# A change to a kernel

A Trainium2 kernel in Tile. Each change is traced through the code before it is run; then its result is given, and at the end why.

## The inputs

From the reference program:

~~~python
kernel_name = 'mk_gnn_preln_d1_gnn_r8_4f5d5f'
~~~

The reference program's inputs, by name, type and shape:

~~~text
x: float32 [12500, 128]
src: int32 [400000]
dst: int32 [400000]
edge_attr_32: float32 [400000, 32]
L0_gnn_W_l: float32 [128, 128]
L0_gnn_W_r: float32 [128, 128]
L0_gnn_W_e: float32 [32, 128]
L0_gnn_att: float32 [8, 16]
L0_gnn_bias: float32 [128]
L0_gnn_ln1_g: float32 [128]
L0_gnn_ln1_b: float32 [128]
L0_gnn_ln2_g: float32 [128]
L0_gnn_ln2_b: float32 [128]
L0_gnn_W1: float32 [128, 256]
L0_gnn_b1: float32 [256]
L0_gnn_W2: float32 [256, 128]
L0_gnn_b2: float32 [128]
~~~

## The kernel

This version passes the check below. Parts that the changes do not touch are left out, as marked.

~~~python
from contextlib import ExitStack
import numpy as np
import concourse.bacc as bacc
import concourse.bass as bass
import concourse.tile as tile
from concourse import mybir
from concourse._compat import with_exitstack
from concourse.bass import ds
from concourse.bass_utils import run_bass_kernel_spmd
from concourse.masks import make_identity
F32 = mybir.dt.float32
BF16 = mybir.dt.bfloat16
# ... lines 13 to 17 left out
PSUM = bass.MemoryType.PSUM
P = 128
H = 8
C = P // H
DE = 32
K = 4
CE = K * P
GT = 7
LO = 32
SLOPE = 0.2
EPS = 1e-5
FAR = 1e30
NO_NODE = 1 << 20
KU = 2
U = KU * P
UP = 2
QP = 4
RU = 16
OR = 3
OW = 172
OS = 176
PW = OR * OS
CLEARED = 4
CLEAR = 4
NB = 8
RING = 30
IDX = 4
W = 32
KN = 24
GW = UP * U + 2
WN = P - DE
QU = QP * UP
XW = P
SX = P + 2 * H
GN = 4
NQ = 16
# ... lines 54 to 60 stand in the diff
RAW_SHIFT = 8
RAW_STEPS = 12
BUSY = 5
LEAD = 2
KEPT = 7
BIG = 2.0**100
CAP = 2.0**120
def row_bcast(ap, n):
    return bass.AP(tensor=ap.tensor, offset=ap.offset, ap=[[0, P], [1, n]])
def column(ap):
    return bass.AP(tensor=ap.tensor, offset=ap.offset, ap=[[1, P], [1, 1]])
def norm_scale(nc, pool, stats, n):
    rstd = pool.tile([P, n], F32, name="rstd")
    nc.vector.tensor_scalar(rstd, stats[:, :, 1], EPS, None, op0=OP.add)
    nc.scalar.activation(rstd, rstd, AF.Sqrt)
    nc.vector.reciprocal(rstd, rstd)
    nmr = pool.tile([P, n], F32, name="nmr")
    nc.vector.scalar_tensor_tensor(nmr, stats[:, :, 0], -1.0, rstd, op0=OP.mult, op1=OP.mult)
    return rstd, nmr
def node_stats(nc, pool, x, n):
    stats = pool.tile([P, n, 2], F32, name="stats")
    for t in range(n):
        s6 = pool.tile([P, 6], F32, name="s6")
        nc.vector.bn_stats(s6, x[:, t, :])
        nc.vector.bn_aggr(stats[:, t, :], s6)
    return stats
def iota(nc, out, pattern, base=0, mult=0):
    nc.gpsimd.iota(out, pattern=pattern, base=base, channel_multiplier=mult, allow_small_or_imprecise_dtypes=True)
def node_groups(nt):
    last = GN - 1
    first = (nt - last) % GN
    at = ([0] if first else []) + list(range(first, nt, GN))
    return [(t, n - t) for t, n in zip(at, at[1:] + [nt])]
def edges_per_node(nt, n_edges):
    return -(-n_edges // (nt * P))
def done_after(nt, n_edges):
    return [-(-(t + n) * P * edges_per_node(nt, n_edges) // U) + SPARE for t, n in node_groups(nt)]
def xr_round(t0, nt, n_edges):
    first = (t0 * P - WN) * edges_per_node(nt, n_edges) // U - SPARE
    return first // QU * QP - WAHEAD - XR_STEPS - 1
def raw_pairs(nt, n_edges):
    n_pr = -(-n_edges // (UP * U))
    at = [xr_round(t, nt, n_edges) + XR_STEPS + 1 for t in range(GN, nt, GN)]
    at = at[:-1] + [r + RAW_SHIFT for r in at[:RAW_MORE]]
    return [(r + RAW_STEPS + AHEAD + 1, r) for r in at if r + RAW_STEPS + AHEAD + 2 < n_pr]
def heads_of(nc, pool, out, att_c, fh):
    nc.vector.tensor_scalar(fh, fh, 0.0, None, op0=OP.is_equal)
    of = pool.tile([P, H], F32, name="of")
    nc.vector.tensor_reduce(of, fh, AX.X, OP.max)
    nc.vector.tensor_scalar(out, of, att_c, None, op0=OP.mult)
# ... lines 111 to 134 left out
):
    nc = tc.nc
    NT = x.shape[0] // P
    NCH = dst.shape[0] // CE
# ... lines 139 to 142 left out
    NUE = -(-n_edges // U)
    NU = -(-NUE // (UP * QP)) * UP * QP
    RP = -(-NU // RU)
# ... lines 146 to 150 left out
    dram = ctx.enter_context(tc.tile_pool(name="dram", bufs=1, space=bass.MemoryType.DRAM))
# ... lines 152 to 155 left out
    dc_dram = dram.tile([RP * RU // UP * PW], BF16, name="dc_dram")
    g_dram = dram.tile([RP * RU // UP * GW], BF16, name="g_dram")
    raw = [{"c": c, "i": i, "round": r, "n": UP * KU} for i, (c, r) in enumerate(raw_pairs(NT, n_edges))]
    raw_dram = dram.tile([len(raw), P, UP * KU, P], F32, name="raw_dram")
    late_dram = dram.tile([len(raw), P, UP * KU, XW], F32, name="late_dram")
# ... lines 161 to 164 left out
    idx_sb = keep.tile([P, IDX, NB * K], I32, name="idx_sb")
    NQU = NU // QU
    at_sb = keep.tile([1, NQU + BEHIND, 1 + QP], I32, name="at_sb")
# ... lines 168 to 185 left out
    zneg = const.tile([P, (NB - 1) * H + P], F32, name="zneg")
# ... lines 187 to 193 left out
    rng = pre.enter_context(tc.tile_pool(name="rng", bufs=1))
# ... lines 195 to 211 left out
    def load_consts():
        for i, v in enumerate((ln2_g, ln2_b, None, b1[0:P], b1[P : 2 * P])):
            if v is not None:
                nc.sync.dma_start(cols[:, 2 + i : 3 + i], column(v))
        nc.sync.dma_start(att_c, bass.AP(tensor=att.tensor, offset=att.offset, ap=[[1, C], [C, H], [1, 1]]))
        nc.sync.dma_start(we_sb, bass.AP(tensor=w_e.tensor, offset=w_e.offset, ap=[[P, DE], [0, QP], [1, P]]))
# ... lines 218 to 239 left out
    first_sb = build.tile([1, NU // UP], I32, name="first_sb")
    src_raw = build.tile([P, len(raw), UP * KU], I32, name="src_raw")
    src_first = build.tile([P, UP * KU], I32, name="src_first")
    def load_first():
        nc.scalar.dma_start(
            src_first,
            bass.AP(tensor=src.tensor, offset=src.offset + raw[0]["c"] * UP * KU, ap=[[NCH * K, P], [1, UP * KU]]),
        )
    def load_raw():
        step = GN * P * edges_per_node(NT, n_edges) // (UP * U)
        for part in (raw[: len(raw) - RAW_MORE], raw[len(raw) - RAW_MORE :]):
            assert all(d["c"] == part[0]["c"] + i * step for i, d in enumerate(part))
            i = part[0]["i"]
            nc.sync.dma_start(
                src_raw[:, i : i + len(part), :],
                bass.AP(
                    tensor=src.tensor, offset=src.offset + part[0]["c"] * UP * KU,
                    ap=[[NCH * K, P], [step * UP * KU, len(part)], [1, UP * KU]],
# ... lines 258 to 261 left out
    def raw_lead(d):
        d["rows"] = build.tile([P, UP * KU], I32, name=f"lead{d['i']}")
        nc.vector.tensor_copy(d["rows"], src_raw[:, d["i"], :])
    def raw_gather(d):
        d["x"] = node.tile([P, UP * KU, P], F32, name="raw", bufs=12)
        for j in range(d["n"]):
            nc.gpsimd.indirect_dma_start(
# ... lines 269 to 271 left out
                in_offset=bass.IndirectOffsetOnAxis(ap=d["rows"][:, j : j + 1], axis=0),
# ... lines 273 to 278 left out
    def load_dst():
# ... lines 280 to 282 left out
        if RP > 1:
            over = min(EP + U + 1, NCH * CE - (RP - 2) * EP)
            whole = (RP - 1) // NQ * NQ
            for a, b in ((0, whole), (whole, RP - 1)):
                if a < b:
                    nc.sync.dma_start(
                        dc[a:b, 0:EP],
                        bass.AP(tensor=dst.tensor, offset=dst.offset + a * EP, ap=[[EP, b - a], [1, EP]]),
                    )
            nc.sync.dma_start(
                dc[RP - 2 : RP - 1, EP:over],
                bass.AP(tensor=dst.tensor, offset=dst.offset + (RP - 1) * EP, ap=[[0, 1], [1, over - EP]]),
            )
            if RP > 2:
                nc.sync.dma_start(
                    dc[0 : RP - 2, EP : EP + U + 1],
                    bass.AP(tensor=dst.tensor, offset=dst.offset + EP, ap=[[EP, RP - 2], [1, U + 1]]),
                )
        nc.sync.dma_start(dc[RP - 1 : RP, 0:rest], dst[(RP - 1) * EP :].rearrange("(o e) -> o e", o=1))
    def weights():
# ... lines 303 to 306 left out
        nc.vector.tensor_scalar(wl_c, wl_sb.rearrange("p (h c) -> p c h", c=C), g1_c, None, op0=OP.mult)
# ... lines 308 to 322 left out
    def edge_constants():
        of = build.tile([P, H], F32, name="of")
        first = firsts[0:1, 0 : NU // UP]
        nc.vector.memset(at_sb[:, 0:BEHIND, 1:], 0.0)
        nc.vector.memset(at_sb[:, NQU:, 0], 0.0)
        nc.vector.tensor_scalar(at_sb[:, 0:NQU, 0], first[:, 0 : NU // UP : QP], float(P * 4), None, op0=OP.mult)
        nc.vector.tensor_scalar(
            at_sb[:, BEHIND:, 1:], first.rearrange("p (q c) -> p q c", c=QP), float(SX * 4), None, op0=OP.mult
# ... lines 331 to 343 left out
        nc.vector.tensor_scalar(zneg[:, (NB - 1) * H : NB * H], of, att_c, -1.0, op0=OP.mult, op1=OP.mult)
    df = rng.tile([RP, EP + U + 1], F32, name="df")
    PARTS = RU // UP
    bad = rng.tile([RP, PARTS + 1], F32, name="bad")
    junk = rng.tile([RP, UP * U], BF16, name="junk")
    fu = rng.tile([RP, RU + UP], F32, name="fu")
    qf = rng.tile([RP, RU // QU], F32, name="qf")
    dlr = rng.tile([RP, RU // UP, OR, OS], BF16, name="dlr")
    gb = rng.tile([RP, PARTS, GW], BF16, name="gb")
    def last_of_units():
        nc.vector.tensor_copy(lu, dc[:, U - 1 : EP : U])
        u = NUE - 1
        nc.sync.dma_start(
            lu[u // RU : u // RU + 1, u % RU : u % RU + 1],
            bass.AP(tensor=dst.tensor, offset=dst.offset + n_edges - 1, ap=[[0, 1], [1, 1]]),
        )
    def from_first():
# ... lines 361 to 363 left out
        nc.vector.tensor_scalar(qf, fu[:, 0:RU:QU], -1.0, None, op0=OP.mult)
    def as_float(i):
        a, b = UP * U * i, UP * U * (i + 1) if i < PARTS - 1 else EP + U + 1
        nc.vector.tensor_copy(df[:, a:b], dc[:, a:b])
    def rises(i):
        a, b = UP * U * i, UP * U * (i + 1)
# ... lines 370 to 373 left out
        nc.vector.tensor_scalar(gb[:, i, 1 : UP * U], junk[:, 0 : UP * U - 1], 0.0, BIG, op0=OP.not_equal, op1=OP.mult)
    def differ(i):
        e = UP * U * i
        nc.scalar.activation(
            dlr[:, i, :, 0:OW], df[:, e : e + OR * OW].rearrange("p (a b) -> p a b", b=OW), AF.Identity,
            bias=qf[:, i // QP : i // QP + 1],
        )
    def keep_differences():
        nc.sync.dma_start(dc_dram.rearrange("(p e) -> p e", e=RU // UP * PW), dlr.rearrange("p i a b -> p (i a b)"))
    def keep_limits():
        nc.sync.dma_start(g_dram.rearrange("(p e) -> p e", e=PARTS * GW), gb.rearrange("p i e -> p (i e)"))
    fit = {}
    def fits():
        lf = rng.tile([RP, RU], F32, name="lf")
        real = rng.tile([RP, RU], F32, name="real")
        off = rng.tile([RP, 4, RU], F32, name="off")
        start = fu[:, 0 : RU + UP].rearrange("p (c u) -> p c u", u=UP)
        ones = rng.tile([RP, 1], F32, name="ones")
        nc.vector.memset(off, 0.0)
        nc.vector.memset(ones, 1.0)
        nc.vector.tensor_copy(lf, lu)
        nc.vector.tensor_sub(
            off[:, 0].rearrange("p (c u) -> p c u", u=UP),
            lf.rearrange("p (c u) -> p c u", u=UP),
            start[:, 0:PARTS, 0:1].to_broadcast([RP, PARTS, UP]),
        )
        nc.vector.tensor_sub(
            off[:, 1].rearrange("p (u k) -> p u k", k=QU),
# ... lines 402 to 404 left out
        apart = off[:, 2].rearrange("p (c u) -> p c u", u=UP)
# ... lines 406 to 409 left out
        nc.vector.scalar_tensor_tensor(
            place, fu[:, 0:RU], edges_per_node(NT, n_edges) / U, place, op0=OP.mult, op1=OP.subtract
        )
        nc.vector.tensor_mul(place, place, place)
        nc.vector.tensor_scalar(off[:, 1], off[:, 1], float(WN - 1), None, op0=OP.is_gt)
        nc.vector.tensor_scalar(off[:, 0], off[:, 0], float(KN - 1), None, op0=OP.is_gt)
        nc.vector.tensor_scalar(off[:, 3], place, float(SPARE**2), None, op0=OP.is_gt)
        nc.vector.tensor_mul(off, off, real[:, None, :].to_broadcast([RP, 4, RU]))
        nc.vector.tensor_reduce(bad[:, PARTS : PARTS + 1], off.rearrange("p k u -> p (k u)"), AX.X, OP.max)
# ... lines 419 to 433 left out
    def root_of(d, r, k):
        roots.setdefault(r, [0, 0])[k] = d["n"]
        d[f"r{k}"] = roots_sb[:, r, k, 0 : d["n"]]
        return d[f"r{k}"]
    def slots(r):
        ns = roots.get(r, [0, 0])
        if ns == [GN, GN]:
            return [roots_sb[:, r]]
        return [roots_sb[:, r, k, 0:n] for k, n in enumerate(ns) if n]
# ... lines 443 to 455 left out
    def x_mean(d, r):
        nc.vector.scalar_tensor_tensor(
            d["m1"], d["stats"][:, 0 : d["n"], 0], -1.0, d["r0"], op0=OP.mult, op1=OP.mult
# ... lines 459 to 465 left out
    def h_mean(d, r):
        nc.vector.tensor_scalar(d["mean"], d["mean"], -1.0 / P, None, op0=OP.mult)
# ... lines 468 to 485 left out
    def h_var(d, r):
        nc.vector.tensor_scalar(root_of(d, r, 1), d["ssq"], 1.0 / P, EPS, op0=OP.mult, op1=OP.add)
# ... lines 488 to 494 left out
    def x_l(d, r):
        n = d["n"]
        d["xl"] = xls[d["t0"] // GN % len(xls)]
        for t in range(n):
            nc.vector.scalar_tensor_tensor(
# ... lines 500 to 503 left out
                op0=OP.mult,
# ... lines 505 to 511 left out
    def xr_steps(pool, bank):
# ... lines 513 to 515 left out
        def load(d):
# ... lines 517 to 520 left out
        def norm(d):
            off = pool.tile([P, GN], F32, name="xr_off")[:, 0 : d["n"]]
            nc.vector.tensor_mul(off, d["mean"], d["r1"])
# ... lines 524 to 529 left out
            for t in range(d["n"]):
                nc.scalar.activation(
                    hn[:, t, :], h[:, t, :], AF.Identity, bias=off[:, t : t + 1], scale=d["r1"][:, t : t + 1]
# ... lines 533 to 545 left out
        def times(d):
# ... lines 547 to 558 left out
        return load, lands, norm, turn, turned, times, keep, store
    def raw_steps(pool, bank):
# ... lines 561 to 563 left out
        def load(d):
# ... lines 565 to 574 left out
            def f(d):
                nc.scalar.activation(d[name], d[name], AF.Sqrt)
            return f
        def scale(d):
            nc.vector.reciprocal(d["r0"], d["r0"])
            nc.vector.scalar_tensor_tensor(
                col_of(d, "m1"), d["stats"][:, :, 0], -1.0, d["r0"], op0=OP.mult, op1=OP.mult
# ... lines 582 to 589 left out
        def turn(d):
            nc.vector.tensor_scalar(d["mean"], d["mean"], -1.0 / P, None, op0=OP.mult)
# ... lines 592 to 605 left out
        def var(d):
            nc.vector.tensor_scalar(d["r1"], d["r1"], 1.0 / P, EPS, op0=OP.mult, op1=OP.add)
        def times(d):
# ... lines 609 to 615 left out
        def rows(d):
            d["xl"] = pool.tile([P, GN, XW], F32, name="l_xl", tag="xr_rows")[:, 0 : d["n"]]
            for t in range(d["n"]):
                nc.vector.scalar_tensor_tensor(
# ... lines 620 to 623 left out
                    op0=OP.mult,
# ... lines 625 to 628 left out
        return load, stats, root("r0"), scale, relu, turn, turned, var, root("r1"), times, rows, store
# ... lines 630 to 654 left out
    with tc.manual_schedule():
# ... lines 656 to 667 left out
        for r in range(max(max(len(qs), 9) + LAST + 1, 16 + PARTS, rows_at[-1] + KEPT + 1)):
            if r == 0:
                count_up()
            for d, at in zip(raw, rows_at):
                if r == at:
                    raw_gather(d)
                if r == at + KEPT:
# ... lines 675 to 679 left out
            if r == 14:
                nc.sync.dma_start(src_sb, src)
                nc.sync.dma_start(
                    idx_sb[:, 0 : IDX - 1], src[:, 0 : (IDX - 1) * NB * K].rearrange("p (b k) -> p b k", b=IDX - 1)
# ... lines 684 to 708 left out
            for late, f in node_stages:
                if 0 <= r - late < len(qs):
                    f(qs[r - late], r)
# ... lines 712 to 717 left out
    with tc.If(fast == 1) as cmp:
        window_edges(
            tc, n_edges, ea_t, NT, NE, NUE, ident, wer, weh, zneg, nodes, local_sb, bias_r, b2_r, w1_sb, w2_sb,
            cols, xl_dram, xl_t, xr_dram, xr_t, dc_dram, g_dram, late_dram, state_dram, state, clear, xr_steps, qs, raw_steps, raw, x_t, out_t, bend_x, src, idx_sb, at_sb, wid,
        )
    with cmp.Else():
        with tc.tile_pool(name="any_h", bufs=1) as any_h:
# ... lines 725 to 733 left out
def feed_forward(tc, NT, NG, ident, b2_r, w1_sb, w2_sb, cols, x_t, out_t, h_sb):
    nc = tc.nc
    g2_c, b2n_c = cols[:, 2:3], cols[:, 3:4]
    with tc.tile_pool(name="ff", bufs=2) as ff, tc.tile_pool(name="ff_ps", bufs=2, space=PSUM) as ff_ps:
# ... lines 738 to 744 left out
        for t0 in range(0, NT, K):
# ... lines 746 to 757 left out
                    AF.Identity,
                    bias=nmrs[:, t0 + i : t0 + i + 1],
                    scale=rstds[:, t0 + i : t0 + i + 1],
                )
                nc.tensor.transpose(tp[:, i, :], hn, ident)
            hT = ff.tile([P, K, P], F32, name="hT")
            nc.vector.tensor_scalar(hT[:, :n, :], tp[:, :n, :], g2_c, b2n_c, op0=OP.mult, op1=OP.add)
            gel = ff.tile([P, 2, K, P], F32, name="gel")
            for k in range(2):
                u_ps = ff_ps.tile([P, K, P], F32, name="u_ps")
                nc.tensor.matmul(
                    u_ps[:, :n, :], w1_sb[:, k * P : (k + 1) * P], hT[:, :n, :], start=True, stop=True
                )
                nc.scalar.activation(gel[:, k, :n, :], u_ps[:, :n, :], AF.Gelu, bias=cols[:, 5 + k : 6 + k])
            y_ps = ff_ps.tile([P, K, P], F32, name="y_ps")
            for i in range(n):
                for k in range(2):
                    nc.tensor.matmul(
                        y_ps[:, i, :], gel[:, k, i, :], w2_sb[:, k, :], start=(k == 0), stop=(k == 1)
                    )
            y = ff.tile([P, K, P], F32, name="y")
            nc.vector.tensor_add(y[:, :n, :], xg[:, :n, :], y_ps[:, :n, :])
            nc.scalar.dma_start(out_t[:, ts, :], y[:, :n, :])
def self_scores(nc, z, xlg, xrg, el_r, att_r, out):
    nc.gpsimd.tensor_add(z, xlg[:, :, 0:P], xrg)
    nc.gpsimd.tensor_add(z, z, el_r[:, None, :].to_broadcast([P, GT, P]))
    nc.vector.scalar_tensor_tensor(z, z, SLOPE, z, op0=OP.mult, op1=OP.max)
    nc.vector.tensor_mul(z, z, att_r[:, None, :].to_broadcast([P, GT, P]))
    nc.vector.tensor_reduce(out, z.rearrange("p t (c h) -> p t h c", h=H), AX.X, OP.add)
def window_edges(
    tc, n_edges, ea_t, NT, NE, NUE, ident, wer, weh, zneg, nodes, local_sb, bias_r, b2_r, w1_sb, w2_sb,
    cols, xl_dram, xl_t, xr_dram, xr_t, dc_dram, g_dram, late_dram, state_dram, state, clear, xr_steps, qs, raw_steps, raw, x_t, out_t, bend_x, src, idx_sb, at_sb, wid,
):
    nc = tc.nc
    SP = mybir.EngineType.SP
# ... lines 793 to 806 stand in the diff
    def tiles_of(c):
        n = min(KP, NE - c * KP)
        return [range(i, min(i + KU, n)) for i in range(0, n, KU)]
    def edges_of(c):
        return [len(t) * P for t in tiles_of(c)]
    with ExitStack() as es:
        once = es.enter_context(tc.tile_pool(name="e_once", bufs=1))
        load = es.enter_context(tc.tile_pool(name="e_load", bufs=2))
        work = es.enter_context(tc.tile_pool(name="e_work", bufs=3))
        ps2 = es.enter_context(tc.tile_pool(name="e_ps2", bufs=2, space=PSUM))
        fin = es.enter_context(tc.tile_pool(name="e_fin", bufs=1))
        EQ = e_pad // QP
        NL = next(n for n in range(1, EQ + 1) if EQ % n == 0 and EQ // n <= 1024)
        LW = EQ // NL
        part = once.tile([P, NL], F32, name="part")
        el = once.tile([P, 2], F32, name="el")
        zws = [once.tile([P, P], F32, name=f"zw{i}") for i in range(NV)]
        dls = [once.tile([P, QP, PW], BF16, name=f"dl{i}") for i in range(ND)]
        ring = once.tile([P, RING, KP, SX], F32, name="ring")
        for t in zws:
            nc.vector.tensor_copy(t[WN:P], weh[WN:P])
        def words(row, top, engine=SP):
            return nc.values_load_multi_w_load_instructions(
                row, engines=[engine], min_val=0, max_val=top,
                skip_runtime_bounds_check_because="the first destination of a unit with edges is a node, and nodes of padding follow the last",
            )[1]
        def rows_at(t, at, n, size):
            return t.rearrange("n f -> (n f)").bitcast(U8)[ds(at, n * size)].rearrange("(n f) -> n f", f=size)
        def slot(c):
            return ring[:, c % RING]
        def row_of(c, j):
            return slot(c)[:, j, 0:P]
        def index(c, j):
            b, i = divmod(c, NB)
# ... lines 841 to 847 stand in the diff
                nc.sync.dma_start(slot(c)[:, :, 0:P], late_dram[of_raw[c]["i"]])
                return
            for t in tiles_of(c):
                for j in t:
                    nc.gpsimd.indirect_dma_start(
                        out=slot(c)[:, j, 0:P],
                        out_offset=None,
                        in_=xl_dram,
                        in_offset=bass.IndirectOffsetOnAxis(ap=index(c, j), axis=0),
                    )
        def window_at(q):
            return nc.s_assert_within(
                words(at_sb[0:1, q, 0:1], NT * P * P * 4)[0], 0, NT * P * P * 4,
                skip_runtime_bounds_check_because="the first node of four pairs is a node",
            )
        def windows(c):
            if c % QP:
                return
            n = min(QP, e_pad // EPR - c)
            ea = load.tile([P, QP, OR * OW], F32, name="ea")
            at = window_at(c // QP)
            dl, zw = dls[c // QP % ND], zws[c // QP % NV]
            nc.sync.dma_start(
                ea[WN:P, 0:n, 0:EPR], bass.AP(
                    tensor=ea_t.tensor, offset=ea_t.offset + c * EPR, ap=[[e_pad, DE], [EPR, n], [1, EPR]]
                ),
            )
            nc.sync.dma_start(
                dl[0:WN, 0:n], bass.AP(
                    tensor=dc_dram.tensor, offset=dc_dram.offset + c * PW, ap=[[0, WN], [PW, n], [1, PW]]
                ),
            )
            nc.sync.dma_start(zw[0:WN, :].bitcast(U8), rows_at(xr_dram, at, WN, P * 4))
            for i in range(c, min(c + QP, n_pr)):
# ... lines 882 to 891 stand in the diff
            d = pairs[c]
            nc.vector.tensor_scalar(
                d["ea"][0:WN].rearrange("p (a b) -> p a b", b=OW),
                d["dl"][0:WN].rearrange("p (a b) -> p a b", b=OS)[:, :, 0:OW],
                wid[0:WN], None, op0=OP.is_equal,
            )
        def combine(c):
            d, e = pairs[c], sum(edges_of(c))
            z = ps2.tile([P, EPR], F32, name="z")
            for j in range(e // P):
                nc.tensor.matmul(
                    z[:, j * P : (j + 1) * P], row_of(c, j)[:, 0:P], ident, start=(j == 0), stop=False, is_transpose=True
                )
            nc.tensor.matmul(z[:, :e], d["zw"], d["ea"][:, :e], start=False, stop=True)
            d["z"] = z
        def slope(c):
            d, e = pairs[c], sum(edges_of(c))
            d["zs"] = work.tile([P, EPR], F32, name="zs", bufs=2)
            nc.scalar.activation(d["zs"][:, :e], d["z"][:, :e], AF.Copy, scale=SLOPE)
        def bend(c):
            d, e = pairs[c], sum(edges_of(c))
            d["m"] = work.tile([P, EPR], F32, name="m")
            nc.vector.tensor_tensor(d["m"][:, :e], d["z"][:, :e], d["zs"][:, :e], op=OP.max)
# ... lines 915 to 921 stand in the diff
            nc.tensor.matmul(
                of_batch[b]["s"][0:HB, :e], zneg[:, k : k + HB], d["m"][:, :e], start=(i == 0),
                stop=(c == batches[b][-1]),
            )
        def lowest(b):
            d = of_batch[b]
            nc.vector.tensor_tensor_scan(
                d["s"][HB:P], d["g"][:, 0:EPR], d["s"][0:HB], BIG, op0=OP.add, op1=OP.min
            )
        def ends(b):
            d = of_batch[b]
            d["p"] = p = work.tile([P, EPR], F32, name="p", bufs=2)
            nc.vector.scalar_tensor_tensor(
                p[HB:P], d["g"][:, 1 : EPR + 1], 0.0, d["s"][HB:P], op0=OP.is_gt, op1=OP.mult
            )
        def lowest_back(b):
            d = of_batch[b]
            back = slice(None, None, -1)
            nc.vector.tensor_tensor_scan(
                d["p"][0:HB, back], d["g"][:, 1 : EPR + 1][:, back], d["s"][HB:P][:, back], BIG, op0=OP.add, op1=OP.min
            )
        def above(b):
            d = of_batch[b]
            p = d["p"][0:HB]
            nc.vector.tensor_tensor(p, p, d["s"][0:HB], op=OP.subtract)
        def weigh(b):
            p = of_batch[b]["p"][0:HB]
            nc.scalar.activation(p, p, AF.Exp)
        def turn(b):
            d = of_batch[b]
            d["t"] = ps2.tile([P, EPR], F32, name="aux")
            for j in range(KP):
                js = slice(j * P, (j + 1) * P)
                nc.tensor.transpose(d["t"][:, js], d["p"][:, js], ident)
        def keep_turned(b):
            d, n = of_batch[b], len(batches[b])
            at = batches[b][0] % RING
            t = d["t"].rearrange("p (j w i h) -> p j w i h", j=KP, w=2, i=NB)
            k = min(n, RING - at)
            for first, a, m in ((0, at, k), (k, 0, n - k)):
                for w in range(2):
                    if m > 0:
                        nc.scalar.copy(
                            ring[:, a : a + m, :, P + w * H : P + (w + 1) * H].rearrange("p i j h -> p j i h"),
                            t[:, :, w, first : first + m],
                        )
        def times(c):
            k = sum(len(t) for t in tiles_of(c))
            rows = slot(c)[:, 0:k, 0:P].rearrange("p j (c h) -> p j c h", h=H)
            nc.vector.tensor_tensor(
                rows, rows, slot(c)[:, 0:k, None, P : P + H].to_broadcast([P, k, C, H]), op=OP.mult
            )
        def own_nodes(q):
            d = of_four[q]
            d["own"] = work.tile([P, QP * KP, W], F32, name="own", bufs=2)
            at = q * QP * KP
            nc.vector.tensor_tensor(
                d["own"],
                nodes[:, None, :].to_broadcast([P, QP * KP, W]),
                local_sb[:, at : at + QP * KP, None].to_broadcast([P, QP * KP, W]),
                op=OP.is_equal,
            )
        def collect(c):
            d, own = pairs[c], of_four[c // QP]["own"]
            d["acc"] = ps2.tile([P, EPR], F32, name="acc")
            js = [j for t in tiles_of(c) for j in t]
            for j in js:
                nc.tensor.matmul(
# ... lines 990 to 999 stand in the diff
                places[q] = words(
                    at_sb[0:1, q + BEHIND, 1:], (state_dram.shape[0] - KN) * SX * 4, mybir.EngineType.Activation
                )
            return places[q]
        def put(c):
            d = pairs[c]
            store = nc.scalar.dma_start(
                rows_at(state_dram, place_of(c // QP)[c % QP], KN, SX * 4), d["rec"][0:KN].bitcast(U8)
            )
            tc.declare_no_dep(
                store.ins, group="states",
                reason="the nodes that pairs store lie apart, which the check of destinations asks",
            )
            tc.add_to_no_dep_group("states", store.ins)
            tc.declare_no_dep(
                store.ins, group="merged",
                reason="pairs behind a node group's round begin above its nodes, which the check of destinations asks",
            )
        def places_of(c):
            if c % QP == 0:
                place_of(c // QP)
        sums = [None] * NL
        def sum_load(i):
            sums[i] = fin.tile([P, LW], F32, name="ea_s", tag="big", bufs=3)
            nc.scalar.dma_start(
                sums[i],
                bass.AP(tensor=ea_t.tensor, offset=ea_t.offset + i * LW, ap=[[e_pad, DE], [EQ, QP], [1, LW]]),
            )
        def sum_up(i):
            nc.vector.tensor_reduce(part[:, i : i + 1], sums[i], AX.X, OP.add)
        def mean(i):
            if i != NL - 1:
                return
            tot = once.tile([P, 1], F32, name="tot")
            nc.vector.tensor_reduce(tot, part, AX.X, OP.add)
            nc.vector.tensor_scalar(tot, tot, 1.0 / n_edges, None, op0=OP.mult)
            bank = ps2.tile([P, EPR], F32, name="acc")
            nc.tensor.matmul(bank[:, 0:1], wer, tot, start=True, stop=True)
            nc.vector.tensor_copy(el[:, 0:1], bank[:, 0:1])
            nc.vector.tensor_scalar(el[:, 1:2], bank[:, 0:1], SLOPE, None, op0=OP.mult)
        groups = [{"t0": t, "n": n, "ts": slice(t, t + n)} for t, n in node_groups(NT)]
        end = groups[-1]
        def near_end(d):
            return any(d is g for g in groups[-2:])
        def own_tile(d, name, shape, dt, tag=None, bufs=1):
            if d is end and name in ("xl", "x", "sc", "h"):
                return fin.tile(shape(d["n"]), dt, name=f"end_{name}")
            return fin.tile(shape(GN), dt, name=f"f_{name}", tag=tag or f"f_{name}", bufs=bufs)
        def tiles(name, d, tag=None):
# ... lines 1049 to 1053 left out
        def f_state(d):
            n, ts = d["n"], d["ts"]
            d["st"] = own_tile(d, "st", lambda n: [P, 2, n, SX], F32, "big", 3)
            for i in range(2):
                load = nc.sync.dma_start(
                    d["st"][:, i, 0:n], state[i][0 : NT * P].rearrange("(t p) f -> p t f", p=P)[:, ts, :]
                )
                tc.add_to_no_dep_group("merged", load.ins)
        def f_load(d):
# ... lines 1063 to 1068 left out
        def f_again(d):
# ... lines 1070 to 1072 left out
        def f_biases(d):
# ... lines 1074 to 1077 left out
        def f_z(d):
# ... lines 1079 to 1087 left out
        def f_bend(d):
# ... lines 1089 to 1094 left out
        def f_score(d):
            n, sc = d["n"], bank_of(d, "sc")
            for i in range(n):
                nc.tensor.matmul(
                    sc[:, i * H : (i + 1) * H], d["m"][:, i, :], zneg[:, (NB - 1) * H : NB * H], start=(i == 0), stop=(i == n - 1)
                )
        def f_kept(d):
# ... lines 1102 to 1104 left out
        def f_low(d):
# ... lines 1106 to 1110 left out
            nc.vector.tensor_scalar(low, st[:, :, :, P : P + H], 0.0, CAP, op0=OP.is_equal, op1=OP.mult)
# ... lines 1112 to 1150 left out
        def f_all(d):
# ... lines 1152 to 1157 left out
            for i, tag in enumerate(("f_e", "f_a", "f_c")):
# ... lines 1159 to 1167 left out
        def h_of(d, t):
            return d["sum"][:, t * P : (t + 1) * P] if d is end else d["h"][:, t, :]
# ... lines 1170 to 1178 left out
        def f_rest(d):
            x = d["x"][:, 0 : d["n"]]
            h = d["sum"].rearrange("p (t f) -> p t f", f=P) if d is end else d["h"][:, 0 : d["n"]]
# ... lines 1182 to 1193 left out
        def f_scale(d):
# ... lines 1195 to 1197 left out
            nc.vector.scalar_tensor_tensor(nmr, d["stats"][:, 0:n, 0], -1.0, rstd, op0=OP.mult, op1=OP.mult)
            hn = tiles("hn", d, "f_c")
            for t in range(n):
                if d is end and t == n - 1:
                    nc.vector.tensor_scalar(
                        hn[:, t, :], h_of(d, t), rstd[:, t : t + 1], nmr[:, t : t + 1], op0=OP.mult, op1=OP.add
# ... lines 1204 to 1218 left out
        def f_turned_too(d):
            n = d["n"]
            nc.vector.tensor_scalar(
                tiles("hT", d, "f_d").rearrange("p t f -> p (t f)"), d["tp"][:, 0 : n * P],
                cols[:, 2:3], cols[:, 3:4], op0=OP.mult, op1=OP.add,
# ... lines 1224 to 1240 left out
                    start=True,
                    stop=True,
                )
            return up
        def f_gelu(k):
            def gelu(d):
                n = d["n"]
                if k == 0:
                    d["gel"] = own_tile(d, "gel", lambda n: [P, 2, n * P], F32, "big", 3)
                nc.scalar.activation(
                    d["gel"][:, k, 0 : n * P], d[f"u{k}"][:, 0 : n * P], AF.Gelu, bias=cols[:, 5 + k : 6 + k]
                )
            return gelu
        def f_down(d):
            y = bank_of(d, "y", "aux" if d is groups[-2] else "acc")
            for i in range(d["n"]):
                for k in range(2):
                    nc.tensor.matmul(
                        y[:, i * P : (i + 1) * P],
                        d["gel"][:, k, i * P : (i + 1) * P],
                        w2_sb[:, k, :],
                        start=(k == 0),
                        stop=(k == 1),
                    )
        def f_store(d):
            n = d["n"]
            up = d["y"][:, 0 : n * P].rearrange("p (t f) -> p t f", f=P)
            d["out"] = y = tiles("yo", d, "f_b")
            if near_end(d):
                nc.vector.tensor_add(y, up, d["x"][:, 0:n])
                return
            nc.vector.tensor_add(up, up, d["x"][:, 0:n])
            nc.vector.tensor_add(up, up, d["h"][:, 0:n])
            nc.vector.tensor_add(y, up, b2_r[:, None, :].to_broadcast([P, n, P]))
        def f_put(d):
# ... lines 1276 to 1295 stand in the diff
            (1, above),
            (2, weigh),
# ... lines 1298 to 1305 stand in the diff
        )
        sum_stages = (
            (0, sum_load),
            (2, sum_up),
            (3, mean),
        )
        SUM_STEP = 2
        early = ((14, f_gelu(1)),)
        steps = (
            (-4, f_load),
            (-2, f_again),
            (-2, f_z),
            (-1, f_bend),
            (0, f_state),
            (1, f_score),
            (2, f_low),
            (3, f_exp),
            (4, f_den),
            (5, f_out),
            (6, f_h),
            (7, f_stats),
            (8, f_root),
            (9, f_scale),
            (10, f_turn),
            (11, f_turned),
            (12, f_up(0)),
            (13, f_up(1)),
            (13, f_gelu(0)),
            (15, f_down),
            (16, f_store),
            (17, f_put),
# ... lines 1337 to 1349 stand in the diff
            (2, f_den),
            (2, f_out),
            (3, f_h),
            (3, f_stats),
            (4, f_root),
            (5, f_scale),
            (5, f_rest),
        )
        after = (
            (-2, f_ready),
            (-2, f_turn),
            (-2, f_turned),
            (-1, up0),
            (-1, up1),
            (-1, gelu0),
            (-1, gelu1),
            (0, f_down),
            (0, f_store),
# ... lines 1368 to 1380 stand in the diff
            (1, f_soon_root),
            (1, f_den),
            (1, f_all),
            (1, f_stats),
            (1, f_root),
            (1, f_scale),
            (1, f_ready),
            (1, f_turn),
            (1, f_turned_too),
            (1, up0),
            (1, up1),
            (1, f_rest),
            (1, gelu0),
            (1, gelu1),
            (1, f_down),
            (1, f_store),
# ... lines 1397 to 1408 stand in the diff
                    if d["round"] + k == r:
                        f(d)
        xr_steps = xr_steps(fin, lambda: ps2.tile([P, EPR], F32, name="aux"))
        for d in qs[1:]:
            d["round"] = xr_round(d["t0"], NT, n_edges)
            assert d["round"] >= -AHEAD
        raw_steps = raw_steps(fin, lambda: ps2.tile([P, EPR], F32, name="aux"))
        assert len(xr_steps) == XR_STEPS and len(raw_steps) == RAW_STEPS
        with tc.manual_schedule():
# ... lines 1418 to 1433 stand in the diff
                    if off == 0 and 0 <= i < NL:
                        f(i)
                in_round(r, steps, groups[:-2])
                in_round(r, soon, groups[-2:-1])
                for k, f in after:
                    if end["round"] + k == r:
                        f(groups[-2])
                in_round(r, last_steps, groups[-1:])
                in_round(r, enumerate(xr_steps), qs[1:])
                in_round(r, enumerate(raw_steps), raw)
                for late, f in late_stages:
                    c = r - late
                    if 0 <= c < n_pr:
                        f(c)
                t, off = divmod(r, CLEAR)
                if off == 0 and CLEARED <= t + CLEARED < NT and t >= 0:
                    tc.declare_no_dep(
                        clear(t + CLEARED).ins, group="states",
                        reason="states stored so far lie below the tile, which the check of destinations asks",
                    )
def any_edges(
    tc, n_edges, dst, dst_tiles, ea_t, NT, NG, NCH, CPP, CP, ident, w_e, att, att_c, bias_r,
    xl_dram, xl_t, xr_t, xr_steps, qs, h_sb, src,
):
    nc = tc.nc
    ctx = ExitStack()
    const = ctx.enter_context(tc.tile_pool(name="any_const", bufs=1))
    keep = ctx.enter_context(tc.tile_pool(name="any_keep", bufs=1))
    src_sb = keep.tile([P, NCH * K], I32, name="src_sb")
    nc.sync.dma_start(src_sb, src)
    self_sb = keep.tile([P, NT, H], F32, name="self_sb")
    dst_sb = keep.tile([P, NCH * K], F32, name="dst_sb")
    range_sb = keep.tile([1, 2, NT], I32, name="range_sb")
    iota_n = const.tile([P, P], F32, name="iota_n")
    nc.gpsimd.iota(iota_n, pattern=[[1, P]], base=0, channel_multiplier=0, allow_small_or_imprecise_dtypes=True)
# ... lines 1469 to 1484 left out
    with tc.tile_pool(name="build", bufs=1) as build:
# ... lines 1486 to 1497 left out
    with tc.tile_pool(name="xr", bufs=1) as xr_pool, tc.tile_pool(name="xr_ps", bufs=1, space=PSUM) as xr_ps:
# ... lines 1499 to 1502 left out
    with tc.tile_pool(name="rng", bufs=1) as rng, tc.tile_pool(name="rng_ps", bufs=1, space=PSUM) as rng_ps:
# ... lines 1504 to 1512 left out
        after = rng.tile([CP, CPP], F32, name="after")
        nc.gpsimd.iota(after, pattern=[[1, CPP]], base=1, channel_multiplier=CPP, allow_small_or_imprecise_dtypes=True)
        before = rng.tile([CP, CPP], F32, name="before")
        nc.vector.tensor_scalar(before, after, -1.0, float(NCH + 1), op0=OP.mult, op1=OP.add)
# ... lines 1517 to 1520 left out
        for k in range(CPP):
            m = rng.tile([CP, NT], F32, name="m", bufs=2)
            nc.vector.tensor_scalar(m, node1, low[:, k : k + 1], None, op0=OP.is_gt)
            nc.vector.scalar_tensor_tensor(m, node0[:CP], top[:, k : k + 1], m, op0=OP.is_le, op1=OP.mult)
            for i, v in enumerate((before, after)):
                nc.vector.scalar_tensor_tensor(
                    ends[:, i, :], m, v[:, k : k + 1], ends[:, i, :], op0=OP.mult, op1=OP.max
# ... lines 1528 to 1537 left out
        first = rng.tile([1, NT], F32, name="first")
        nc.vector.tensor_scalar(first, ends_row[:, 0, :], -1.0, float(NCH), op0=OP.mult, op1=OP.add)
        num = rng.tile([1, NT], F32, name="num")
        nc.vector.tensor_sub(num, ends_row[:, 1, :], first)
        nc.vector.tensor_scalar(range_sb[:, 1, :], num, 0.0, None, op0=OP.max)
        nc.vector.tensor_scalar(range_sb[:, 0, :], first, float(NCH - 1), None, op0=OP.min)
# ... lines 1544 to 1547 left out
    with tc.tile_pool(name="mean", bufs=3) as mean, tc.tile_pool(name="mean1", bufs=1) as mean1, tc.tile_pool(
        name="mean_ps", bufs=1, space=PSUM
    ) as mean_ps:
# ... lines 1551 to 1558 left out
        nc.vector.tensor_scalar(tot, tot, 1.0 / n_edges, None, op0=OP.mult)
# ... lines 1560 to 1564 left out
    with tc.tile_pool(name="self", bufs=2) as sp:
# ... lines 1566 to 1573 left out
    with ExitStack() as es:
        once = es.enter_context(tc.tile_pool(name="once", bufs=1))
        pipe_pool = es.enter_context(tc.tile_pool(name="pipe", bufs=1))
        work = es.enter_context(tc.tile_pool(name="work", bufs=2))
# ... lines 1578 to 1584 left out
        acc = once.tile([P, H, C + 1], F32, name="acc")
        with tc.For_i(0, NT) as t:
            first = nc.values_load(range_sb[0:1, 0, ds(t, 1)], min_val=0, max_val=NCH - 1)
# ... lines 1588 to 1595 left out
            def load(pipe, i):
                c = nc.s_assert_within(
                    first + i, 0, NCH - 1, skip_runtime_bounds_check_because="first + num is at most NCH"
# ... lines 1599 to 1602 left out
                for j in range(K):
                    nc.gpsimd.indirect_dma_start(
# ... lines 1605 to 1607 left out
                        in_offset=bass.IndirectOffsetOnAxis(ap=idx[:, j : j + 1], axis=0),
# ... lines 1609 to 1611 left out
                ea = pipe.intermediate_tile([DE, CE], F32, name="ea")
# ... lines 1613 to 1616 left out
            def score(pipe, i, loaded):
# ... lines 1618 to 1649 left out
                nc.vector.scalar_tensor_tensor(
                    al, out_d[:, :, None].to_broadcast([P, K, H]), -FAR, al_ps, op0=OP.mult, op1=OP.add
# ... lines 1652 to 1654 left out
                at = work.tile([LO + H, CE], BF16, name="at")
                nc.scalar.copy(at, at_ps)
                nc.vector.tensor_sub(at[LO:], at_ps[LO:], at[LO:])
                mx = pipe.intermediate_tile([P, H], F32, name="mx")
                for h in range(H):
                    ab = ps2.tile([P, CE], F32, name="ab")
                    nc.tensor.matmul(ab, pick[:, h, :], at, start=True, stop=True)
# ... lines 1662 to 1668 left out
            def collect(pipe, i, scored):
# ... lines 1670 to 1696 left out
            tc.For_i_pipelined([load, score, collect], 0, num, pool=pipe_pool, unroll=4)
# ... lines 1698 to 1726 left out
):
    x, src, dst, ea = (np.asarray(a) for a in (x, src, dst, edge_attr_32))
    n_nodes, n_edges = x.shape[0], src.shape[0]
# ... lines 1730 to 1761 left out
    for name, a in ins.items():
        a = np.ascontiguousarray(a)
        arrays[f"in_{name}"] = a
        args[name] = nc.dram_tensor(f"in_{name}", a.shape, mybir.dt.from_np(a.dtype), kind="ExternalInput").ap()
# ... lines 1766 to 1770 left out
~~~

## The check

Each version is built for the chip and then run in the instruction-level simulator with its race detector on. The run must end, and the outputs must be finite and agree with the reference within bounds. A version can fail by a data race, a semaphore race, a deadlock, NaN or inf, wrong values, a read of memory that it has not written, or a refusal by the build. The simulator fills memory that was never written with NaN and refuses most reads of bytes that still belong to an earlier tile. Tile gives a tile its slot at its first write; tiles of one tag take their slots in the order in which the code first writes them, while other ready work may be reordered; a deadlock over slots is found when the kernel is built.

## Change 1, to the kernel above

~~~diff
--- before.py
+++ after.py
@@ -54,7 +54,6 @@
 SPARE = 8
 AHEAD = 4
 WAHEAD = 4
-PUT = 18
 BEHIND = 5
 XR_STEPS = 8
 RAW_MORE = 6
@@ -793,14 +792,26 @@
     KP = UP * KU
     EPR = UP * U
     MULT = 14
-    COLLECT = 15
+    READY = 7
+    HASTE = 23
     NV = 2
     ND = 3
     e_pad = ea_t.shape[1]
     n_pr = -(-NE // KP)
     pairs = [{} for _ in range(n_pr)]
-    batches = [range(c, min(c + NB, n_pr)) for c in range(0, n_pr, NB)]
+    batches = []
+    while not batches or batches[-1][-1] + 1 < n_pr:
+        c = batches[-1][-1] + 1 if batches else 0
+        batches.append(range(c, min(c + (NB if c < n_pr - HASTE else NB // 2), n_pr)))
     of_batch = [{} for _ in batches]
+    batch_at = {c: (b, i) for b, cs in enumerate(batches) for i, c in enumerate(cs)}
+    blocks = [range(c, min(c + NB, n_pr)) for c in range(0, n_pr, NB)]
+    mult = []
+    for c in range(n_pr):
+        fastest = max([0] + [r + (mult[-2:] == [r, r]) for r in mult[-1:]])
+        ready = batches[batch_at[c][0]][-1] + READY
+        mult.append(max(ready, fastest) if c >= n_pr - HASTE else c + MULT)
+    put_at = [r + (1 if c >= n_pr - HASTE else 4) for c, r in enumerate(mult)]
     fours = [range(c, min(c + QP, n_pr)) for c in range(0, n_pr, QP)]
     of_four = [{} for _ in fours]
     of_raw = {d["c"]: d for d in raw}
@@ -841,7 +852,7 @@
             return idx_sb[:, b % IDX, i * KP + j : i * KP + j + 1]
         def indices(b):
             b += IDX - 1
-            if b < len(batches):
+            if b < len(blocks):
                 nc.sync.dma_start(idx_sb[:, b % IDX], src[:, b * NB * KP : (b + 1) * NB * KP])
         def gather(c):
             if c in of_raw:
@@ -882,10 +893,11 @@
                 pairs[i].update(ea=ea[:, i - c], dl=dl[:, i - c], zw=zw)
         def limits(b):
             d = of_batch[b]
-            d["g"] = load.tile([NB * H, GW], BF16, name="g")
+            c, n = batches[b][0], len(batches[b])
+            d["g"] = load.tile([NB * H, GW], BF16, name="g", bufs=3)
             nc.sync.dma_start(
-                d["g"], bass.AP(
-                    tensor=g_dram.tensor, offset=g_dram.offset + b * NB * GW, ap=[[GW, NB], [0, H], [1, GW]]
+                d["g"][0 : n * H], bass.AP(
+                    tensor=g_dram.tensor, offset=g_dram.offset + c * GW, ap=[[GW, n], [0, H], [1, GW]]
                 ),
             )
         def place(c):
@@ -915,7 +927,7 @@
         HB = NB * H
         def score(c):
             d, e = pairs[c], sum(edges_of(c))
-            b, i = divmod(c, NB)
+            b, i = batch_at[c]
             if i == 0:
                 of_batch[b]["s"] = ps2.tile([P, EPR], F32, name="s")
             k = (NB - 1 - i) * H
@@ -990,10 +1002,14 @@
                     d["acc"][0:W, 0:SX], own[:, c % QP * KP + j, :], slot(c)[:, j, :],
                     start=(j == js[0]), stop=(j == js[-1]),
                 )
+            if c >= n_pr - HASTE:
+                keep_sums(c)
         def keep_sums(c):
             d = pairs[c]
             d["rec"] = work.tile([W, SX], F32, name="rec", bufs=5)
             nc.scalar.copy(d["rec"], d["acc"][0:W, 0:SX])
+            if c >= n_pr - HASTE:
+                put(c)
         places = {}
         def place_of(q):
             if q not in places:
@@ -1276,20 +1292,19 @@
             nc.sync.dma_start(out_t[:, d["ts"], :], d["out"])
         stages = (
             (-AHEAD, gather),
-            (COLLECT, collect),
-            (MULT, times),
+            ([r + 1 for r in mult], collect),
+            (mult, times),
             (1, slope),
             (0, combine),
             (2, score),
             (-1, place),
             (1, bend),
-            (COLLECT + 1, keep_sums),
-            (PUT, put),
-            (PUT - 1, places_of),
+            (put_at[: n_pr - HASTE], put),
+            ([r + 2 for r in mult[: n_pr - HASTE]], keep_sums),
+            ([r - 1 for r in put_at], places_of),
         )
         batch_stages = (
-            (-11, limits),
-            (-9, indices),
+            (-6, limits),
             (0, lowest),
             (0, ends),
             (1, lowest_back),
@@ -1298,8 +1313,11 @@
             (3, turn),
             (4, keep_turned),
         )
+        block_stages = (
+            (-9, indices),
+        )
         four_stages = (
-            (COLLECT - 1, own_nodes),
+            (mult, own_nodes),
         )
         late_stages = (
             (-WAHEAD, windows),
@@ -1337,13 +1355,13 @@
         )
         up0, up1, gelu0, gelu1 = f_up(0), f_up(1), f_gelu(0), f_gelu(1)
         soon = (
-            (-14, f_load),
-            (-12, f_again),
-            (-12, f_z),
-            (-11, f_bend),
-            (-11, f_biases),
-            (-10, f_score),
-            (-9, f_kept),
+            (-10, f_load),
+            (-8, f_again),
+            (-8, f_z),
+            (-7, f_bend),
+            (-7, f_biases),
+            (-6, f_score),
+            (-5, f_kept),
             (0, f_state),
             (1, f_low),
             (1, f_exp),
@@ -1368,13 +1386,13 @@
             (1, f_put),
         )
         last_steps = (
-            (-26, f_load),
-            (-24, f_again),
-            (-24, f_z),
-            (-23, f_bend),
-            (-23, f_biases),
-            (-22, f_score),
-            (-21, f_kept),
+            (-20, f_load),
+            (-17, f_again),
+            (-17, f_z),
+            (-16, f_bend),
+            (-16, f_biases),
+            (-15, f_score),
+            (-14, f_kept),
             (0, f_state),
             (1, f_low),
             (1, f_exp),
@@ -1397,12 +1415,23 @@
             (1, f_put),
         )
         GAP = 23
-        last_round = n_pr + PUT
+        last_round = put_at[-1]
         free = SUM_STEP * (NL - 1) + 7
         for d, u in zip(groups, done_after(NT, n_edges)):
-            d["round"] = max(free, (u // UP if u < NUE else n_pr) + PUT + 1)
+            d["round"] = max(free, put_at[min(u // UP, n_pr - 1)] + 1)
             free = d["round"] + GAP
-        end["round"] = n_pr + PUT
+        end["round"] = last_round
+        def in_turn(n, late, f, step=1):
+            for i in range(n):
+                if isinstance(late, list) and i * step >= len(late):
+                    break
+                r = late[i * step] if isinstance(late, list) else late + i * step
+                order.setdefault(f, {}).setdefault(r, []).append(i)
+        order = {}
+        for late, f in stages:
+            in_turn(n_pr, late, f)
+        for late, f in four_stages:
+            in_turn(len(fours), late, f, QP)
         def in_round(r, table, groups=groups):
             for k, f in table:
                 for d in groups:
@@ -1418,16 +1447,15 @@
             for r in range(-AHEAD, max(last_round, groups[-1]["round"] + 18)):
                 in_round(r, early, groups[:-2])
                 for late, f in stages:
-                    c = r - late
-                    if 0 <= c < n_pr:
+                    for c in order[f].get(r, ()):
                         f(c)
-                for late, f in batch_stages:
-                    for b, cs in enumerate(batches):
-                        if r - late == cs[-1] + 2:
-                            f(b)
+                for table, parts in ((batch_stages, batches), (block_stages, blocks)):
+                    for late, f in table:
+                        for b, cs in enumerate(parts):
+                            if r - late == cs[-1] + 2:
+                                f(b)
                 for late, f in four_stages:
-                    q, off = divmod(r - late, QP)
-                    if off == 0 and 0 <= q < len(fours):
+                    for q in order[f].get(r, ()):
                         f(q)
                 for late, f in sum_stages:
                     i, off = divmod(r - late, SUM_STEP)
~~~

### Trace

1. Hunks in order.
   - `PUT` goes. `COLLECT` gives way to `READY = 7` and `HASTE = 23`. New tables are `batches` (8 pairs, or 4 once the first pair is at or past `n_pr - HASTE`), `batch_at`, `blocks`, `mult` and `put_at`.
   - `indices` bounds by `blocks`.
   - `limits`: tag `g` gets 3 slots, and the DMA writes `d["g"][0 : n * H]`, n rows from `c * GW`.
   - `score` takes `(b, i)` from `batch_at`.
   - `collect` calls `keep_sums` in the hasty tail, and that calls `put` (tags `acc`, `rec`).
   - `stages` takes lists; `limits` moves from -11 to -6; `indices` moves to `block_stages`; `own_nodes` goes by `mult`.
   - `soon` and `last_steps` have later leading offsets. Node group rounds come from `put_at`.
   - `in_turn` and `order` replace the arithmetic in the round loop.

2. Batches by hand, with N = `n_pr`. First trip: c = 0 gives range(0, 8). A middle trip gives range(8m, 8m+8). The first start at or above N-23 gives four pairs, and so on to N; the last one is cut by `min(..., n_pr)`. The loop stops when the last element + 1 equals N. Every pair is in exactly one batch, so `batch_at` is total. With N above 23 at least five batches have four pairs or fewer.

3. Is `mult` early for any pair? `keep_turned` runs at last + 2 + 4 = last + 6, and `times` reads those ring columns at `ready` = last + 7 or later. An ordinary pair uses c + 14, and in an 8-batch the first pair has last = c + 7, so last + 7 = c + 14. An ordinary pair always lies in a batch started below N-23, hence in an 8-batch. The scores are in the ring before the product; `batches[batch_at[c][0]][-1] + READY` closes this.

4. `fastest` lets two pairs share a round: after [r, r] it gives r + 1. The list never decreases. `collect` takes `r + 1`, and `own_nodes` takes `mult[q * QP]`, one round before the first `collect` of its four. `in_turn` steps by `QP` into the list and stops at its end. `own` exists before it is read.

5. `places_of` runs at `put_at - 1`, which for the tail is `mult`, while the tail's `put` comes with `collect` at `mult + 1`. `place_of` creates the register values on first demand and keeps them in `places`. No key is missed. `"rec"` is a fresh tile per `keep_sums`, with 5 slots. Ordinary pairs keep at r + 2 and put at r + 4, so few live together.

6. PSUM slots of `acc` (`ps2`, 2 slots) at the seam. c = N-25: mult N-11, collect N-10, keep N-9. c = N-24: mult N-10, collect N-9, keep N-8. c = N-23: its batch ends at N-17 at most (8-batch begun at N-24) or at N-20 (half batch), so ready is N-10 at most; `fastest` is N-10. Its collect is therefore also in round N-9.

7. In round N-9 the code writes collect(N-24), collect(N-23) with its keep and put, and only later keep_sums(N-25). Three `acc` tiles are wanted, and N-23 needs the slot of N-25. On strictly code-ordered queues ScalarE would hold keep_sums(N-23) in front of keep_sums(N-25), a cycle. Does the order hold? For its data keep_sums(N-25) needs only collect(N-25), and ready work may be moved ahead of a first write that lacks a slot. What `manual_schedule` fixes is not printed. This is a possible deadlock, not a certain one.

8. The other PSUM tags: a half batch from c0 holds `s` from round c0 + 2 (`score`) to c0 + 6 (`above` at last + 3). The next begins at c0 + 6, so two slots carry it. `p` lives from last + 2 to last + 5, with batches 4 rounds apart, inside 2 slots.

9. Score matmul in a half batch: `k = (NB - 1 - i) * H` with i = 0..3 gives 56, 48, 40, 32, and `zneg[:, k : k + HB]` ends at 120 at most, the tensor being (8-1)*8 + 128 = 184 wide. The matmul writes `s[0:HB]`, all 64 rows, the unused ones with zero products. `start=(i == 0)` clears the bank's bits as the Trainium skill requires for the first matmul of a group. `s` rows 32 to 63 are therefore written.

10. The same question for `g`. The tile is `load.tile([NB * H, GW], BF16, name="g", bufs=3)`, 64 partitions. For a half batch n = 4, and the only write printed is `d["g"][0 : n * H]`, partitions 0 to 31. Before the change the DMA wrote `d["g"]` whole, `[[GW, NB], [0, H], [1, GW]]`, for every batch, a short last one included.

11. Who reads partitions 32 to 63? `lowest` passes `d["g"][:, 0:EPR]` beside `d["s"][0:HB]`, with HB = NB * H = 64: all 64 partitions. `ends` reads `d["g"][:, 1 : EPR + 1]` into `p[HB:P]`, again 64, and `lowest_back` the same. None of the three is altered by the diff, and none is cut to `n * H`. Nothing else, memset or DMA, fills the upper half.

12. What lies there? With three slots and 8-pair batches first, each slot holds an older batch's `g` by the time the first half batch takes one. Partitions 32 to 63 then still belong to that earlier tile. Does it matter that `keep_turned` copies only `t[:, :, w, first : first + m]`, n = 4 pairs? That discards the results of the bad rows, so final values would be unharmed, but the read itself is made by the VectorE scan and is what the check refuses. It occurs on every schedule, since no instruction writes those bytes in this tile.

13. Remaining places, briefly. `limits` at last - 4 is round c0 - 1 for a half batch, and its last reader is at last + 3, so three slots suffice. The source `c * GW` with n rows stays inside `g_dram`. `indices` keeps its 8-pair block timing at last - 7, as before. The ring of 30 rows: gather(c) comes at c - 4, and pair c - 30 is collected at about c - 15, well earlier. Three `g` slots of 514 BF16 are about 1 KiB more per partition, small growth.

14. Weighing: the unwritten upper half of `g` in every half batch is certain, first met at `lowest` of the first batch of four pairs. The slot order on `acc` at the seam could stop the build sooner, but it rests on how far ready work is moved. The forecast is a refused read of another tile's bytes, with deadlock as the second possibility.

Verdict before the run: it reads memory that it has not written, or goes out of bounds (chance of passing: 8 in 100).

### Result

The version deadlocked.

~~~text
DeadlockException: Deadlock detected!
Tile acc_37455 (needed by I-37456, InstMatmult from kernel.py::1001) is waiting for a slot of tag 'acc' (without tag= or offset=, a tile's tag is its name) of pool 'e_ps2' (bufs=2); all of that tag's slots are held by acc_37396, acc_37429.
Tile ea_37675 (needed by I-37679, InstDMACopy from kernel.py::881) is waiting for a slot of tag 'ea' (without tag= or offset=, a tile's tag is its name) of pool 'e_load' (bufs=2); all of that tag's slots are held by ea_37225, ea_37436.
If the tiles on a line above must be live at the same time, raise bufs= for their tag or give some of them another tag.
  line 1795, in kernel: with tile.TileContext(nc) as tc:
~~~

## Trying a fix

Step 7 found it: acc_37455 waits in `collect`, both slots held. Because ea_37436 is numbered between acc_37429 and acc_37455, one holder is likely a node group's bank; ea_37675 waits downstream. Every keep must precede the next collect. The unwritten `g` of steps 10-12 is mended too.

~~~diff
--- before.py
+++ after.py
@@ -901,4 +901,11 @@
                 ),
             )
+            if n < NB:
+                nc.sync.dma_start(
+                    d["g"][n * H :], bass.AP(
+                        tensor=g_dram.tensor, offset=g_dram.offset + (c + n - NB) * GW,
+                        ap=[[GW, NB - n], [0, H], [1, GW]],
+                    ),
+                )
         def place(c):
             d = pairs[c]
@@ -1003,5 +1010,5 @@
                     start=(j == js[0]), stop=(j == js[-1]),
                 )
-            if c >= n_pr - HASTE:
+            if c >= n_pr - HASTE - 1:
                 keep_sums(c)
         def keep_sums(c):
@@ -1293,4 +1300,5 @@
         stages = (
             (-AHEAD, gather),
+            ([r + 2 for r in mult[: n_pr - HASTE - 1]], keep_sums),
             ([r + 1 for r in mult], collect),
             (mult, times),
@@ -1301,5 +1309,4 @@
             (1, bend),
             (put_at[: n_pr - HASTE], put),
-            ([r + 2 for r in mult[: n_pr - HASTE]], keep_sums),
             ([r - 1 for r in put_at], places_of),
         )
@@ -1419,5 +1426,5 @@
         free = SUM_STEP * (NL - 1) + 7
         for d, u in zip(groups, done_after(NT, n_edges)):
-            d["round"] = max(free, put_at[min(u // UP, n_pr - 1)] + 1)
+            d["round"] = max(free, max(put_at[: u // UP + 1]) + 1)
             free = d["round"] + GAP
         end["round"] = last_round
~~~

Each `acc` of a pair is now kept before the next `collect`, pair N-24 included, so collects need one slot and a node bank may hold the other. Five `rec` slots still cover the seam by count. Short batches fill `g` with finite earlier rows, whose results are dropped. The round maximum covers `put_at` falling at the seam. Main risk: node stages in left-out lines may hold two banks of `acc` or `aux` at the new offsets. Chance of passing: 66 in 100.

The patched version passed the check.

The run confirms the patch as a whole, in the check and not on a chip; no hunk was tried alone, the `g` fill and the round maximum included. The node bank remains a reading of the tile numbers, since the lines that would place it on `acc` are left out. By the same numbers the reported wait is not quite the one that step 7 drew: no `windows` call stands between the two collects of round N-9, so `acc_37455` is more likely the tile of N-24, with N-25 and the bank in the slots. The cycle through `keep_sums(N-23)` is the same. "Every keep must precede the next collect" is too wide: the passing kernel lists `(COLLECT, collect)` before `(COLLECT + 1, keep_sums)`. The patch cures the cycle, giving up the one-round delay of N-24's copy.

## Why change 1 failed

The rule comes from the two slots and the written order: a copy whose `collect` still waits for a slot must not stand, on the same engine, ahead of the copy that frees that slot. Before the change one pair was collected in a round, and ScalarE copied the pairs in their order, so a waiting `collect` could always be let through. At the seam `keep_sums(N-23)`, called inside `collect`, overtook the listed copies of N-25 and N-24.

On a chip. The build stops while the instructions are being ordered, so no program exists and nothing reaches a chip.

The trace in hindsight. Step 7 had the cycle: "ScalarE would hold keep_sums(N-23) in front of keep_sums(N-25)". It then assumed that "ready work may be moved ahead" on the same engine and called the deadlock only possible. `with tc.manual_schedule():` was printed around this loop, and the Trainium skill states that ScalarE's queue is strict FIFO. The first pointed to keeping the written order; the second says only that the engine keeps whatever order it is given.

Step 6 counted only the `collect` tiles. Step 1 named `last_steps`, but no step counted its banks, although `(-17, f_z)` and `(-16, f_bend)` lie a round apart there and `f_down` shows that node groups also draw on `acc`.

Step 2 miscounted: an 8-pair batch begun at N-24 leaves 16 pairs, so at least four batches, not five, have four pairs or fewer. This has no part in the failure. Step 8 put `p`, a tile of the SBUF pool `work`, among the PSUM tags, and it left `z` and `aux` uncounted.

No step noticed that `put_at` falls at the seam, from N-6 for pair N-24 to N-9 for N-23, while node group rounds were taken from a single entry.

Step 14 ranked a read in the simulator above a deadlock over slots, which is found when the kernel is built and so is met first.

The half-written `g` of steps 10 to 12 follows from the printed lines: `lowest` reads 64 rows where a half batch wrote 32. The build stopped before any such read, so its outcome is not run. The patched version fills all 64 rows.

To carry over. When a change moves a consumer ahead of an earlier one on its engine, or lets two producers share a round, write out each engine's order at the seam and count every holder of the slot tag, the node groups' banks included. A cycle found there ranks above any fault that needs the simulator.
